# A change to a kernel

A Trainium2 kernel in raw Bass. Each change is traced through the code before it is run; then its result is given, and at the end why.

## The inputs

From the reference program:

~~~python
kernel_name = 'mk_conv_seq_d2_conv_nchw256_r2_99af2b'
~~~

The reference program's inputs, by name, type and shape:

~~~text
x: float32 [16, 128, 32, 32]
L0_conv_conv_w: float32 [128, 128]
L0_conv_bn_gamma: float32 [128]
L0_conv_bn_beta: float32 [128]
L0_conv_convW_w: float32 [128, 256, 3, 3]
L0_conv_convW_b: float32 [128]
L0_conv_bnW_gamma: float32 [128]
L0_conv_bnW_beta: float32 [128]
L1_conv_W: float32 [128, 128]
L1_conv_b: float32 [128]
~~~

## The kernel

This version passes the check below. Parts that the changes do not touch are left out, as marked.

~~~python
import concourse.bass as bass
from concourse import mybir
from contextlib import ExitStack
def wavelet_conv_median_kernel(nc, x, w1_t, w3_t, w2_t, vectors, out):
    fp32 = mybir.dt.float32
    fp32r = mybir.dt.float32r
    ALU = mybir.AluOpType
    ACT = mybir.ActivationFunctionType
    IMAGES, CH, H, W = x.shape
    PIX = H * W
    HALF = PIX // 2
    BANDS = 4
    BAND = PIX // BANDS
    DIAG = BANDS - 1
    BANK = 512
    BH, BW = H // 2, W // 2
    KY = KX = 3
    PITCH = W + 1
    COLS = H * PITCH + 1
    ROWS = H + 1
    EPS = 1e-5
    LOW = -1.0e30
    PAIRS = IMAGES // 2
    R_HALF, X_HALF = 0, 1
    WARM_UP, KEEP_WARM = 8, 30
    FILLS = {n: 1 for n in range(6, 16)}
    PRE = (2, 3)
    SPLIT = tuple(range(4, IMAGES))
    BY_DVE = (0, 2)
    BY_POOL = tuple(n for n in range(IMAGES) if n not in BY_DVE)
    SUMMED = (1, 3, 7, 9, 12)
    OWN = [n for n in range(IMAGES) if n not in SUMMED]
    BN3_AT, FINISH_AT = 11, (15, 17, 19, 21, 23, 25, 27, 29)
    HALVED = (0, 1)
    UNITS = [(n, row, rows) for n in range(IMAGES)
             for row, rows in (((0, H // 2), (H // 2, H // 2)) if n in HALVED else ((0, H),))]
    PARTS_ALL = 2 * len(UNITS)
    def last_unit(n):
        return max(u for u, unit in enumerate(UNITS) if unit[0] == n)
    x_img = x.rearrange("n c h w -> c n (h w)")
    out_img = out.rearrange("n c h w -> c n (h w)")
    ctx = ExitStack()
    with ctx:
        def sb(name, shape, dt=fp32):
            return ctx.enter_context(nc.sbuf_tensor(name, shape, dt))
        def sem(name):
            return ctx.enter_context(nc.semaphore(name))
        def at(ap, off, dims):
            return bass.AP(ap.tensor, ap.offset + off, [list(ap.ap[0])] + [list(d) for d in dims])
        y = sb("y", [CH, (IMAGES * ROWS + 1) * W])
        z = sb("z", [CH, IMAGES, PIX])
        raw_place = sb("raw_place", [CH, PIX])
        xu03 = [sb(f"xu03_{k}", [CH, PIX]) for k in range(2)]
        ru12 = [sb(f"ru12_{k}", [CH, PIX]) for k in range(2)]
        ru03 = [sb(f"ru03_{k}", [CH, PIX]) for k in range(2)]
        x_hi, x_lo = (sb(n, [CH, PIX], fp32r) for n in ("x_hi", "x_lo"))
        taps_hi, taps_lo = (sb(n, [CH, 2 * KY * CH], fp32r) for n in ("taps_hi", "taps_lo"))
        UP = BW + 1
        ODD = H * UP
        eo = sb("eo", [CH, 2 * H * UP + 1])
        wt = sb("wt", [CH, 2 * KY * KX * CH])
        v1 = sb("v1", [CH, 2 * KY * CH])
        w1 = sb("w1", [CH, CH])
        w2 = sb("w2", [CH, CH])
        p_kept = [sb(f"p_kept{k}", [CH, BANK]) for k in range(2)]
        sorted_cols = sb("sorted_cols", [CH, 3 * COLS])
        col_lo, col_mid, col_hi = (sorted_cols[:, k * COLS:(k + 1) * COLS] for k in range(3))
        odd_rows = [sorted_cols[:, k * HALF:(k + 1) * HALF] for k in range(2)]
        outer_taps = sorted_cols[:, PIX:PIX + 2 * KY * CH]
# ... lines 70 to 85 left out
        zeros = sb("zeros", [CH, CH], mybir.dt.bfloat16)
        zero_cols = at(zeros[:, :], 0, [[0, BANK // CH], [1, CH]])
        singles = sb("singles", [CH, 19])
        (abs_g3, neg_abs_g3, signed_b, beta_bias2, y_total, sq_total, mean3, off3, neg_off3, sq_eps3, var3, sd3, r3, newton3,
         scale3, neg_scale3, shift3, shift3_bias2, mid3) = (singles[:, k:k + 1] for k in range(19))
        conv_ps = ctx.enter_context(nc.psum_tensor("conv_ps", [CH, 2, PIX], fp32))
        one_ps = ctx.enter_context(nc.psum_tensor("one_ps", [CH, 2, PIX], fp32))
        tmp1, tmp2 = one_ps[:, 0, :], one_ps[:, 1, :]
        x_in = [sem(f"x_in{n}") for n in range(IMAGES)]
        raw_in = [sem(f"raw_in{k}") for k in range(2)]
        hi_taps_made = sem("hi_taps_made")
        lo_taps_made = sem("lo_taps_made")
        x_hi_made = sem("x_hi_made")
        x_lo_made = sem("x_lo_made")
        vec_in = sem("vec_in")
        w1_in = sem("w1_in")
        w2_in = sem("w2_in")
        w3_in = [sem(f"w3_in{k}") for k in range(2)]
        pads_set = sem("pads_set")
        w1_halved = sem("w1_halved")
        xu12_by_dve = sem("xu12_by_dve")
        xu12_by_pool = sem("xu12_by_pool")
        z_made = sem("z_made")
        odd_kept = sem("odd_kept")
        bands_made = sem("bands_made")
# ... lines 111 to 128 left out
        ru12_made = sem("ru12_made")
# ... lines 130 to 133 left out
        xu03_made = sem("xu03_made")
        x_edges_made = sem("x_edges_made")
        p_done = sem("p_done")
        q_done = sem("q_done")
        p_copied = sem("p_copied")
        seeded = sem("seeded")
        y_done = sem("y_done")
# ... lines 141 to 157 left out
        out_ready = sem("out_ready")
        out_sent = sem("out_sent")
        def slot(n):
            first = n * (ROWS * W) + W
            return y[:, first:first + PIX]
        def zslot(n):
            return z[:, n, :]
        def even_rows(ap):
            return at(ap, 0, [[HALF, 2], [2 * BW, BH], [1, BW]])
        def other_rows(ap):
            return at(ap, BW, [[HALF, 2], [2 * BW, BH], [1, BW]])
        def raw(n):
            return ru03[1] if n == 1 else raw_place
        def fl(t):
            return t.bitcast(fp32)
        def mid_taps(half):
            return at(wt[:, :], (half * KY * KX + 1) * CH, [[KX * CH, KY], [1, CH]])
        def tap_part(t, b):
            return at(t[:, :], b * KY * CH, [[CH, KY], [1, CH]])
        def whole_taps(b):
            return at(v1[:, :], X_HALF * KY * CH, [[CH, KY], [1, CH]]) if b == 0 else mid_taps(X_HALF)
        def wait_xu12(engine, n):
            if n in BY_DVE:
                engine.wait_ge(xu12_by_dve, BY_DVE.index(n) + 1)
            else:
                engine.wait_ge(xu12_by_pool, BY_POOL.index(n) + 1)
        def make_xu12(v, n):
            e, o = at(zslot(n), 0, [[2, HALF]]), at(zslot(n), 1, [[2, HALF]])
            v.tensor_tensor(slot(n)[:, 0:HALF], e, o, ALU.add)
            return v.tensor_tensor(slot(n)[:, HALF:PIX], e, o, ALU.subtract)
        def make_ru12(v, n):
            a_v = at(zslot(n), 0, [[HALF, 2], [BW, BH], [1, BW]])
            h_d = at(zslot(n), BAND, [[HALF, 2], [BW, BH], [1, BW]])
            v.tensor_tensor(even_rows(ru12[n % 2][:, :]), a_v, h_d, ALU.add)
            return v.tensor_tensor(other_rows(ru12[n % 2][:, :]), a_v, h_d, ALU.subtract)
        block = ctx.enter_context(nc.Block())
        @block.sync
        def _(sp):
            sp.dma_start(w1[:, :], w1_t).then_inc(w1_in, 16)
            w3_cols = w3_t.rearrange("c t o -> c (t o)")
            for n in range(IMAGES):
                sp.dma_start(zslot(n), x_img[:, n, :]).then_inc(x_in[n], 16)
                if n == 5:
                    sp.dma_start(vec[:, :], vectors).then_inc(vec_in, 16)
                if n in (5, 9):
                    half = X_HALF if n == 5 else R_HALF
                    cols = slice(half * KY * KX * CH, (half + 1) * KY * KX * CH)
                    sp.dma_start(wt[:, cols], w3_cols[:, cols]).then_inc(w3_in[half], 16)
            sp.dma_start(w2[:, :], w2_t).then_inc(w2_in, 16)
            for n in range(IMAGES):
                if n >= 2:
                    sp.wait_ge(raw_in[n % 2], 16 * (n // 2))
                    sp.wait_ge(xu03_made, n if n > 2 else 1)
                    sp.wait_ge(x_edges_made, n if n > 2 else 1)
                sp.dma_start(raw(n)[:, :], x_img[:, n, :]).then_inc(raw_in[n % 2], 16)
            for n in range(IMAGES - 1):
                if n in SUMMED:
                    sp.wait_ge(out_by_pool, SUMMED.index(n) + 1)
                else:
                    sp.wait_ge(out_ready, OWN.index(n) + 1)
                sp.dma_start(out_img[:, n, :], slot(n)).then_inc(out_sent, 16)
            for part in range(2):
                sp.wait_ge(out_ready, len(OWN) + part)
                half = slice(part * HALF, (part + 1) * HALF)
                sp.dma_start(out_img[:, IMAGES - 1, half], slot(IMAGES - 1)[:, half]).then_inc(out_sent, 16)
            sp.wait_ge(out_sent, 16 * (IMAGES + 1))
        @block.gpsimd
        def _(pool):
            G = nc.gpsimd
            G.memset(at(y[:, :], 0, [[ROWS * W, IMAGES + 1], [1, W]]), LOW)
            G.memset(at(eo[:, :], BW, [[UP, H]]), 0.0)
            G.memset(at(eo[:, :], ODD, [[UP, H]]), 0.0).then_inc(pads_set, 1)
            def mix_taps(half, count):
                pool.wait_ge(w3_in[half], 16)
                row = [[KX * CH, KY], [1, CH]]
                left, mid, right = (at(wt[:, :], (half * KY * KX + kx) * CH, row) for kx in range(KX))
                dense = [[CH, KY], [1, CH]]
                outer = at(outer_taps, half * KY * CH, dense)
                G.tensor_tensor(outer, left, right, ALU.add).then_inc(outer_summed, 1)
                pool.wait_ge(outer_summed, count)
                G.tensor_tensor(at(v1[:, :], half * KY * CH, dense), mid, outer, ALU.add).then_inc(v1_mixed, 1)
                pool.wait_ge(v1_mixed, count)
                return G.tensor_tensor(mid, mid, outer, ALU.subtract)
            for n in BY_POOL:
                pool.wait_ge(x_in[n], 16)
                make_xu12(G, n).then_inc(xu12_by_pool, 1)
                if n == min(FILLS) - 1:
                    mix_taps(X_HALF, 1).then_inc(x_taps_mixed, 1)
            mix_taps(R_HALF, 2).then_inc(taps_mixed, 1)
            def make_xu03(n):
                k = n % 2
                pool.wait_ge(raw_in[k], 16 * (n // 2 + 1))
                if n >= 2:
                    pool.wait_ge(y_done, 2 * (last_unit(n - 2) + 1))
                r = raw(n)[:, :]
                G.tensor_tensor(at(xu03[k][:, :], 1, [[BW, H], [1, BW - 1]]), at(r, 1, [[W, H], [2, BW - 1]]),
                                at(r, 3, [[W, H], [2, BW - 1]]), ALU.subtract)
                G.tensor_tensor(at(xu03[k][:, :], HALF, [[BW, H], [1, BW - 1]]), at(r, 2, [[W, H], [2, BW - 1]]),
                                at(r, 0, [[W, H], [2, BW - 1]]), ALU.subtract).then_inc(xu03_made, 1)
            def make_ru03(n):
                k = n % 2
                pool.wait_ge(ru12_made, n + 1)
                u1, u2 = (at(ru12[k][:, :], off, [[BW, H], [1, BW]]) for off in (0, HALF))
                even = at(eo[:, :], 0, [[UP, H], [1, BW]])
                right = at(eo[:, :], 1, [[UP, H], [1, BW]])
                left = at(eo[:, :], ODD, [[UP, H], [1, BW]])
                odd = at(eo[:, :], ODD + 1, [[UP, H], [1, BW]])
                if n > 0:
                    pool.wait_ge(ru03_made, n)
                G.tensor_tensor(even, u1, u2, ALU.add)
                G.tensor_tensor(odd, u1, u2, ALU.subtract).then_inc(eo_made, 1)
                pool.wait_ge(eo_made, n + 1)
                if n >= 2:
                    pool.wait_ge(rows_read, last_unit(n - 2) + 1)
                G.tensor_tensor(at(ru03[k][:, :], 0, [[BW, H], [1, BW]]), left, odd, ALU.subtract)
                G.tensor_tensor(at(ru03[k][:, :], HALF, [[BW, H], [1, BW]]), right, even, ALU.subtract).then_inc(ru03_made, 1)
            def make_lo(n):
                pool.wait_ge(x_hi_made, SPLIT.index(n) + 1)
                G.tensor_tensor(x_lo[:, :], slot(n), fl(x_hi[:, :]), ALU.subtract).then_inc(x_lo_made, 1)
            pool.wait_ge(pads_set, 1)
            for n in range(2):
                make_xu03(n)
            pool.wait_ge(x_edges_made, 2)
            for n in range(2):
                make_ru03(n)
            for b in range(2):
                pool.wait_ge(hi_taps_made, b + 1)
                G.tensor_tensor(tap_part(taps_lo, b), whole_taps(b), tap_part(fl(taps_hi), b), ALU.subtract).then_inc(lo_taps_made, 1)
            for n in range(2, IMAGES):
                if n > 3:
                    pool.wait_ge(mids_read, last_unit(n - 3) + 1)
                pool.wait_ge(bands_normed, n + 1)
                pool.wait_ge(q_done, last_unit(n - 2) + 1)
                pool.wait_ge(ru03_made, n - 1)
                make_ru12(G, n).then_inc(ru12_made, 1)
                if n in SPLIT:
                    make_lo(n)
                make_ru03(n)
                make_xu03(n)
            def map_x1(n):
                G.tensor_scalar(slot(n), slot(n), scale3[:, :], shift3_bias2[:, :], ALU.mult, ALU.add).then_inc(x1_by_pool, 1)
            pool.wait_ge(bn3_ready, 1)
            def corners_of_halves(n, count):
                for b in range(2):
                    pool.wait_ge(half_normed, count + b)
                    G.memset(at(zslot(n), b * (H - 1) * W, [[W - 1, 2]]), 0.0).then_inc(half_ready, 1)
            corners_of_halves(0, 1)
            map_x1(0)
            for n in range(1, IMAGES - 1):
                pool.wait_ge(med_normed, n)
                G.memset(at(zslot(n), 0, [[(H - 1) * W, 2], [W - 1, 2]]), 0.0).then_inc(med_ready, 1)
                if n in OWN:
                    map_x1(n)
                if n - 3 in SUMMED:
                    pool.wait_ge(x1_by_act, SUMMED.index(n - 3) + 1)
                    pool.wait_ge(mix_kept, SUMMED.index(n - 3) + 1)
                    G.tensor_tensor(slot(n - 3), slot(n - 3), zslot(n - 3), ALU.add).then_inc(out_by_pool, 1)
            map_x1(IMAGES - 1)
            if IMAGES - 4 in SUMMED:
                pool.wait_ge(x1_by_act, len(SUMMED))
                pool.wait_ge(mix_kept, len(SUMMED))
                G.tensor_tensor(slot(IMAGES - 4), slot(IMAGES - 4), zslot(IMAGES - 4), ALU.add).then_inc(out_by_pool, 1)
            corners_of_halves(IMAGES - 1, 3)
        @block.tensor
        def _(pe):
            def bank(u, b):
                return conv_ps[:, u % 2, b * BANK:(b + 1) * BANK]
            def through_w1(n):
                wait_xu12(pe, n)
                if n >= 2:
                    pe.wait_ge(bands_made, n - 1)
                for b in range(2):
                    mm = nc.tensor.matmul(one_ps[:, n % 2, b * BANK:(b + 1) * BANK], w1[:, :],
                                          slot(n)[:, b * BANK:(b + 1) * BANK], start=True, stop=True)
                mm.then_inc(z_made, 1)
            def taps(half, kx, ky):
                if kx is None:
                    return v1[:, (half * KY + ky) * CH:(half * KY + ky + 1) * CH]
                col = (half * KY * KX + ky * KX + kx) * CH
                return wt[:, col:col + CH]
            KY_ORDER = (1, 0, 2)
            def product(u, b, half, kx, plane, ky, start=False, stop=False, onto=False):
                n, row, rows = UNITS[u]
                dy = ky - 1
                r0, r1 = max(row, -dy), min(row + rows, H - dy)
                return nc.tensor.matmul(bank(u, b)[:, (r0 - row) * BW:(r1 - row) * BW], taps(half, kx, ky),
                                        plane[:, (r0 + dy) * BW:(r1 + dy) * BW], start=start, stop=stop, skip_group_check=onto)
            def planes(pair_of_planes):
                return pair_of_planes[:, 0:HALF], pair_of_planes[:, HALF:PIX]
            def pq_of_x(u, b, ky):
                plane = planes(slot(UNITS[u][0]))[b]
                product(u, b, X_HALF, (None, 1)[b], plane, ky, start=ky == KY_ORDER[0])
            def split_products(u, b, part, parts_taps, start=False, stop=False):
                for ky in KY_ORDER:
                    dy = ky - 1
                    r0, r1 = max(0, -dy), min(H, H - dy)
                    col = (b * KY + ky) * CH
                    mm = nc.tensor.matmul(bank(u, b)[:, r0 * BW:r1 * BW], parts_taps[:, col:col + CH],
                                          part[:, b * HALF + (r0 + dy) * BW:b * HALF + (r1 + dy) * BW],
                                          start=start and ky == KY_ORDER[0], stop=stop and ky == KY_ORDER[-1])
                return mm
            def split_pq(u, b, done):
                n = UNITS[u][0]
                pe.wait_ge(x_hi_made, SPLIT.index(n) + 1)
                split_products(u, b, x_hi, taps_hi, start=True)
                if n == SPLIT[0]:
                    pe.wait_ge(lo_taps_made, b + 1)
                split_products(u, b, x_hi, taps_lo)
                if b == 0:
                    pe.wait_ge(ru12_made, n + 1)
                for ky in KY_ORDER:
                    product(u, b, R_HALF, (None, 1)[b], planes(ru12[n % 2][:, :])[b], ky)
                pe.wait_ge(x_lo_made, SPLIT.index(n) + 1)
                split_products(u, b, x_lo, taps_hi, stop=True).then_inc(done, 1)
            def pq_of_r(u, b, done):
                plane = planes(ru12[UNITS[u][0] % 2][:, :])[b]
                onto = UNITS[u][0] in PRE
                for ky in KY_ORDER:
                    mm = product(u, b, R_HALF, (None, 1)[b], plane, ky, stop=ky == KY_ORDER[-1] and not onto, onto=onto)
                mm.then_inc(done, 1)
            def fill_bank(u, b):
                rest = slice(UNITS[u][2] * BW, BANK)
                nc.tensor.matmul(bank(u, b)[:, rest], zeros[:, :], at(zeros[:, :], 0, [[0, (BANK - UNITS[u][2] * BW) // CH], [1, CH]]),
                                 start=False, stop=False, skip_group_check=True)
            def pq(u):
                for b, done in enumerate((p_done, q_done)):
                    pe.wait_ge(squares_summed, 2 * (u - 2) + b + 1)
                    if UNITS[u][0] in SPLIT:
                        split_pq(u, b, done)
                        continue
                    if UNITS[u][0] in PRE:
                        pe.wait_ge(pre_put, 2 * PRE.index(UNITS[u][0]) + b + 1)
                    else:
                        for ky in KY_ORDER:
                            pq_of_x(u, b, ky)
                    if u + 2 < len(UNITS) and UNITS[u + 2][0] in PRE and UNITS[u][2] < H:
                        fill_bank(u, b)
                    if b == 0:
                        pe.wait_ge(ru12_made, UNITS[u][0] + 1)
                    pq_of_r(u, b, done)
            def outputs(u):
                n = UNITS[u][0]
                pe.wait_ge(seeded, u + 1)
                pe.wait_ge(xu03_made, n + 1)
                pe.wait_ge(x_edges_made, n + 1)
                for b in range(2):
                    for ky in KY_ORDER:
                        product(u, b, X_HALF, (0, 2)[b], planes(xu03[n % 2][:, :])[b], ky, onto=True)
                    if b == 0:
                        pe.wait_ge(ru03_made, n + 1)
                    for ky in KY_ORDER:
                        mm = product(u, b, R_HALF, (0, 2)[b], planes(ru03[n % 2][:, :])[b], ky, onto=True)
                    mm.then_inc(y_done, 1)
            pe.wait_ge(warm, 1)
            for _ in range(WARM_UP):
                nc.tensor.matmul(conv_ps[:, 0, 0:BANK], zeros[:, :], zero_cols, start=True, stop=True)
            pe.wait_ge(w1_halved, 1)
            early = [(u, b, ky) for u in range(2) for b in range(2) for ky in KY_ORDER]
            for n in range(IMAGES):
                through_w1(n)
                if n == min(FILLS):
                    pe.wait_ge(taps_halved, 2)
                for _ in range(FILLS.get(n, 0)):
                    pq_of_x(*early.pop(0))
            for u, b, ky in early:
                pq_of_x(u, b, ky)
            for i, n in enumerate(PRE):
                pe.wait_ge(bands_made, IMAGES - 1 + i)
                for b in range(2):
                    for ky in KY_ORDER:
                        dy = ky - 1
                        r0, r1 = max(0, -dy), min(H, H - dy)
                        mm = nc.tensor.matmul(one_ps[:, i, b * BANK + r0 * BW:b * BANK + r1 * BW], taps(X_HALF, (None, 1)[b], ky),
                                              planes(slot(n))[b][:, (r0 + dy) * BW:(r1 + dy) * BW],
                                              start=ky == KY_ORDER[0], stop=ky == KY_ORDER[-1])
                mm.then_inc(pre_done, 1)
            pe.wait_ge(taps_mixed, 1)
            pe.wait_ge(first_sums_made, 1)
            pq_of_r(0, 0, p_done)
            pe.wait_ge(ru12_made, 1)
            pq_of_r(0, 1, q_done)
            for b, done in enumerate((p_done, q_done)):
# ... lines 440 to 445 left out
            def mix(n, k):
                if 0 < n < IMAGES - 1:
                    pe.wait_ge(med_ready, n)
                for b in range(2):
                    if n in (0, IMAGES - 1):
                        pe.wait_ge(half_ready, (1 if n == 0 else 3) + b)
                    half = slice(b * BANK, (b + 1) * BANK)
                    mm = nc.tensor.matmul(conv_ps[:, k, half], w2[:, :], zslot(n)[:, half], start=True, stop=True)
                    if b == 1 or n == IMAGES - 1:
                        mm.then_inc(mix_done, 1)
            other = len(UNITS) % 2
            pe.wait_ge(squares_summed, PARTS_ALL - 2)
# ... lines 458 to 470 left out
        def _(act):
            S = nc.scalar
            act.wait_ge(w1_in, 16)
            S.mul(w1[:, :], w1[:, :], 0.5).then_inc(w1_halved, 1)
            def keep_odd(n):
                act.wait_ge(z_made, n + 1)
                if n >= 2:
                    act.wait_ge(bands_made, n - 1)
                S.activation(at(odd_rows[n % 2], 0, [[BAND, 2], [BW, BH], [1, BW]]), other_rows(one_ps[:, n % 2, :]),
                             ACT.Identity).then_inc(odd_kept, 1)
            def diag_sums(src, shape, group, first=False):
                total, squares = (t[:, group:group + 1] for t in (diag_sum, diag_sq))
                if not first:
                    act.wait_ge(diag_summed, 2 * group)
                S.activation(at(unread, 0, shape), src, ACT.Identity, accum_out=total).then_inc(diag_summed, 1)
                if first:
                    act.wait_ge(diag_summed, 1)
                    S.mul(diag_neg_shift[:, :], total, -1.0 / (2 * BAND)).then_inc(diag_shift_set, 1)
                    act.wait_ge(diag_shift_set, 1)
                S.activation(at(unread, HALF, shape), src, ACT.Square, bias=diag_neg_shift[:, :], accum_out=squares).then_inc(diag_summed, 1)
            def pair_diag_sums(p):
                act.wait_ge(bands_made, 2 * p + 2)
                two = z[:, 2 * p:2 * p + 2, :].rearrange("c a q -> c (a q)")
                diag_sums(at(two, DIAG * BAND, [[PIX, 2], [1, BAND]]), [[BAND, 2], [1, BAND]], p, p == 0)
            for n in range(IMAGES):
                keep_odd(n)
                if n == min(FILLS) - 1:
                    act.wait_ge(x_taps_mixed, 1)
                    mid = at(wt[:, :], (X_HALF * KY * KX + 1) * CH, [[KX * CH, KY], [1, CH]])
                    S.mul(v1[:, X_HALF * KY * CH:2 * KY * CH], v1[:, X_HALF * KY * CH:2 * KY * CH], 0.5).then_inc(taps_halved, 1)
                    S.mul(mid, mid, 0.5).then_inc(taps_halved, 1)
                if n >= 3 and n % 2:
                    pair_diag_sums((n - 3) // 2)
            for i in range(2):
                n = IMAGES - 2 + i
                act.wait_ge(bands_made, n + 1)
                diag_sums(z[:, n, DIAG * BAND:PIX], [[1, BAND]], PAIRS - 1 + i)
            def norm_bands(n):
                for b in range(BANDS):
                    band = zslot(n)[:, b * BAND:(b + 1) * BAND]
                    ins = S.activation(band, band, ACT.Relu, bias=bn1[:, 5, b:b + 1], scale=bn1[:, 4, b:b + 1])
                    if n == 0 and b == 1:
                        ins.then_inc(first_pair_normed, 1)
                ins.then_inc(bands_normed, 1)
            def x_edges(n):
                k = n % 2
                act.wait_ge(raw_in[k], 16 * (n // 2 + 1))
                if n >= 2:
                    act.wait_ge(y_done, 2 * (last_unit(n - 2) + 1))
                S.mul(at(xu03[k][:, :], 0, [[HALF + BW - 1, 2], [BW, H]]), at(raw(n)[:, :], 1, [[W - 3, 2], [W, H]]),
                      -1.0).then_inc(x_edges_made, 1)
            def round_x(n):
                if n != SPLIT[0]:
                    act.wait_ge(q_done, last_unit(SPLIT[SPLIT.index(n) - 1]) + 1)
                S.activation(x_hi[:, :], slot(n), ACT.Identity).then_inc(x_hi_made, 1)
            act.wait_ge(var1_ready, 1)
            S.sqrt(bn1[:, 1, :], bn1[:, 0, :]).then_inc(sd1_ready, 1)
            for n in range(2):
                x_edges(n)
            act.wait_ge(taps_halved, 2)
            for b in range(2):
                S.activation(tap_part(taps_hi, b), whole_taps(b), ACT.Identity).then_inc(hi_taps_made, 1)
            act.wait_ge(bn1_ready, 1)
            for n in range(2):
                norm_bands(n)
            def keep_p(u):
                cols = UNITS[u][2] * BW
                act.wait_ge(p_done, u + 1)
                if u >= 2:
                    act.wait_ge(seeded, u - 1)
                S.activation(p_kept[u % 2][:, 0:cols], conv_ps[:, u % 2, 0:cols], ACT.Identity).then_inc(p_copied, 1)
            def keep_y(u, b):
                n, row, rows = UNITS[u]
                part, cols = 2 * u + b, rows * BW
                src = conv_ps[:, u % 2, b * BANK:b * BANK + cols]
                act.wait_ge(y_done, part + 1)
                S.activation(at(slot(n), row * W + b, [[2, cols]]), src, ACT.Identity, scale=sgn[:, :],
                             accum_out=y_sum[:, part:part + 1]).then_inc(y_kept, 1)
                if part == 0:
                    act.wait_ge(y_kept, 1)
                    S.mul(neg_shift[:, :], y_sum[:, 0:1], -1.0 / cols).then_inc(shift_set, 1)
                    act.wait_ge(shift_set, 1)
                S.activation(src, src, ACT.Square, bias=neg_shift[:, :], scale=sgn[:, :],
                             accum_out=y_sq[:, part:part + 1]).then_inc(squares_summed, 1)
            act.wait_ge(sgn_ready, 1)
            for u in range(2):
                keep_p(u)
            for i, n in enumerate(PRE):
                act.wait_ge(pre_done, i + 1)
                S.activation(slot(n), one_ps[:, i, :], ACT.Identity).then_inc(pre_kept, 1)
            norm_bands(2)
            def put_early(u, b):
                n = UNITS[u][0]
                act.wait_ge(pre_kept, PRE.index(n) + 1)
                act.wait_ge(squares_summed, 2 * (u - 2) + b + 1)
                S.activation(conv_ps[:, u % 2, b * BANK:(b + 1) * BANK], slot(n)[:, b * BANK:(b + 1) * BANK],
                             ACT.Identity).then_inc(pre_put, 1)
            for u in range(len(UNITS)):
                n, row, rows = UNITS[u]
                for b in range(2):
                    keep_y(u, b)
                    if u + 2 < len(UNITS) and UNITS[u + 2][0] in PRE:
                        put_early(u + 2, b)
                if u + 2 < len(UNITS):
                    keep_p(u + 2)
                if u == last_unit(n):
                    if n + 2 < IMAGES:
                        x_edges(n + 2)
                    if n + 3 < IMAGES:
                        norm_bands(n + 3)
                if u + 2 < len(UNITS) and UNITS[u + 2][0] + 1 in SPLIT and u + 2 == last_unit(UNITS[u + 2][0]) and u > 1:
                    round_x(UNITS[u + 2][0] + 1)
            act.wait_ge(var3_ready, 1)
            S.sqrt(sd3[:, :], var3[:, :]).then_inc(sd3_ready, 1)
            act.wait_ge(bn3_ready, 1)
            def norm_median(n):
                act.wait_ge(med_made, n + 1)
                if n in (0, IMAGES - 1):
                    for b in range(2):
                        half = z[:, n, b * BANK:(b + 1) * BANK]
                        S.activation(half, half, ACT.Relu, bias=shift3[:, :], scale=scale3[:, :]).then_inc(half_normed, 1)
                    return
                S.activation(zslot(n), zslot(n), ACT.Relu, bias=shift3[:, :], scale=scale3[:, :]).then_inc(med_normed, 1)
            for n in range(IMAGES):
                norm_median(n)
                if n in SUMMED:
                    S.activation(slot(n), slot(n), ACT.Relu, bias=shift3[:, :], scale=scale3[:, :]).then_inc(x1_by_act, 1)
                if n - 2 in SUMMED:
                    act.wait_ge(mix_done, n - 1)
                    S.activation(zslot(n - 2), conv_ps[:, n % 2, :], ACT.Identity, bias=cb2).then_inc(mix_kept, 1)
        @block.vector
        def _(dve):
            count = [0]
            def after(back=0):
                dve.wait_ge(dve_done, count[0] - back)
            def step(ins):
                count[0] += 1
                ins.then_inc(dve_done, 1)
            def chain(*args, op):
                step(op(*args))
                after()
            V = nc.vector
            V.memset(zeros[:, :], 0.0).then_inc(warm, 1)
            def split_x(n):
                dve.wait_ge(x_in[n], 16)
                make_xu12(V, n).then_inc(xu12_by_dve, 1)
            def bands(n):
                dve.wait_ge(odd_kept, n + 1)
                even = even_rows(one_ps[:, n % 2, :])
                odd = at(odd_rows[n % 2], 0, [[BAND, 2], [BW, BH], [1, BW]])
                V.tensor_tensor(at(zslot(n), 0, [[HALF, 2], [BW, BH], [1, BW]]), even, odd, ALU.add)
                V.tensor_tensor(at(zslot(n), BAND, [[HALF, 2], [BW, BH], [1, BW]]), even, odd, ALU.subtract).then_inc(bands_made, 1)
            def pair_stats(p, b):
                dve.wait_ge(bands_made, 2 * p + 2)
                two = z[:, 2 * p:2 * p + 2, :].rearrange("c a q -> c (a q)")
                step(V.bn_stats(stats1[:, b, p, :], at(two, b * BAND, [[PIX, 2], [1, BAND]])))
            def image_stats(n, group):
                dve.wait_ge(bands_made, n + 1)
                for b in range(DIAG):
                    step(V.bn_stats(stats1[:, b, group, :], z[:, n, b * BAND:(b + 1) * BAND]))
# ... lines 631 to 648 left out
            def aggregate(b):
                step(V.bn_aggr(mv1[:, b, :], stats1[:, b, :, :].rearrange("c a s -> c (a s)")))
# ... lines 651 to 691 left out
            def seed_even(u):
                cols = UNITS[u][2] * BW
                p_bank, q_bank = (conv_ps[:, u % 2, b * BANK:b * BANK + cols] for b in range(2))
                dve.wait_ge(p_copied, u + 1)
                dve.wait_ge(q_done, u + 1)
                V.tensor_tensor(p_bank, p_kept[u % 2][:, 0:cols], q_bank, ALU.add)
            def seed_odd(u):
                cols = UNITS[u][2] * BW
                q_bank = conv_ps[:, u % 2, BANK:BANK + cols]
                V.tensor_tensor(q_bank, p_kept[u % 2][:, 0:cols], q_bank, ALU.subtract).then_inc(seeded, 1)
            def median(n, kept, pair0=0, pairs=BH, step=step, early=None, late=None):
                r0, nr = 2 * pair0, 2 * pairs
                first = n * (ROWS * W) + r0 * W
                top = y[:, first:first + (nr + 2) * W]
                dve.wait_ge(y_kept, kept)
                even = at(top, W, [[2 * W, pairs], [1, W]])
                odd = at(top, 2 * W, [[2 * W, pairs], [1, W]])
                third = at(top, 0, [[2 * W, pairs], [3 * W, 2], [1, W]])
                def sorted_rows(off):
                    return at(tmp1, off, [[W, pairs], [1, W]])
                def twice(off):
                    return at(tmp1, off, [[W, pairs], [0, 2], [1, W]])
                def cols(t):
                    return at(t, r0 * PITCH + 1, [[2 * PITCH, pairs], [PITCH, 2], [1, W]])
                def highs():
                    return at(zslot(n), r0 * W, [[W, nr], [1, W]])
                step(V.tensor_tensor(sorted_rows(0), even, odd, ALU.min))
                V.tensor_tensor(sorted_rows(HALF), even, odd, ALU.max).then_inc(rows_read, 1)
                after()
                step(V.tensor_tensor(cols(col_mid), twice(0), third, ALU.max))
                if n > 0:
                    dve.wait_ge(med_made, n)
                step(V.tensor_tensor(cols(col_lo), twice(0), third, ALU.min))
                dve.wait_ge(rows_read, kept // 2)
                step(V.tensor_tensor(cols(col_hi), twice(HALF), third, ALU.max))
                after(2)
                step(V.tensor_tensor(cols(col_mid), twice(HALF), cols(col_mid), ALU.min))
                def pair(t, k):
                    return at(t, r0 * PITCH + 1 + k, [[PITCH, nr], [2, BW]])
                def outer(t):
                    return at(t, r0 * PITCH, [[PITCH, nr], [2, BW], [3, 2]])
                def both(off):
                    return at(tmp1, off, [[BW, nr], [1, BW], [0, 2]])
                def padded(t):
                    return at(t, r0 * PITCH + 1, [[PITCH, nr], [2, BW], [1, 2]])
                def body(t):
                    return at(t, r0 * PITCH + 1, [[PITCH, nr], [1, W]])
                p1 = at(tmp1, 0, [[BW, nr], [1, BW]])
                p2 = at(tmp1, HALF, [[BW, nr], [1, BW]])
                dense3 = at(tmp2, 0, [[W, nr], [2, BW], [1, 2]])
                dense = at(tmp2, 0, [[W, nr], [1, W]])
                after(2)
                step(V.tensor_tensor(p1, pair(col_lo, 0), pair(col_lo, 1), ALU.max))
                after(1)
                step(V.tensor_tensor(p2, pair(col_hi, 0), pair(col_hi, 1), ALU.min))
                after(1)
                step(V.tensor_tensor(dense3, both(0), outer(col_lo), ALU.max))
                after(1)
                step(V.tensor_tensor(at(zslot(n), r0 * W, [[W, nr], [2, BW], [1, 2]]), both(HALF), outer(col_hi), ALU.min))
                after(1)
                step(V.tensor_tensor(p1, pair(col_mid, 0), pair(col_mid, 1), ALU.min))
                after(1)
                V.tensor_tensor(p2, pair(col_mid, 0), pair(col_mid, 1), ALU.max).then_inc(mids_read, 1)
                if early is not None:
                    seed_even(early)
                    seed_odd(early)
                after(1)
                step(V.tensor_tensor(body(col_lo), dense, highs(), ALU.min))
                dve.wait_ge(mids_read, kept // 2)
                step(V.tensor_tensor(padded(col_hi), both(HALF), outer(col_mid), ALU.min))
                after(1)
# ... lines 763 to 780 left out
            EARLY, LATE = {}, {}
# ... lines 782 to 784 left out
            def medians(pieces, step=step):
                for n, pair0, pairs, u in pieces:
                    ins = median(n, 2 * (u + 1), pair0, pairs, step, EARLY.get(u), LATE.get(u))
                    if pair0 + pairs == BH:
                        ins.then_inc(med_made, 1)
                    else:
                        step(ins)
# ... lines 792 to 802 left out
            def second_batch_norm():
                dve.wait_ge(squares_summed, PARTS_ALL)
                N = IMAGES * PIX
# ... lines 806 to 827 left out
            def finish(n, first=0, count=PIX, part=0):
                dve.wait_ge(x1_by_pool, OWN.index(n) + 1)
                dve.wait_ge(mix_done, n + 1 + part)
                v = slot(n)[:, first:first + count]
                V.scalar_tensor_tensor(v, v, cb2, conv_ps[:, n % 2, first:first + count], ALU.max, ALU.add).then_inc(out_ready, 1)
# ... lines 833 to 836 left out
            def step_and_more(ins):
                step(ins)
                done[0] += 1
                if done[0] in place:
                    place.pop(done[0])()
# ... lines 842 to 848 left out
def kernel(**inputs):
# ... lines 850 to 866 left out
    aps = [nc.dram_tensor(k, v.shape, mybir.dt.from_np(v.dtype), kind="ExternalInput").ap() for k, v in arrays.items()]
    shape = arrays["x"].shape
    out = nc.dram_tensor("out", shape, mybir.dt.float32, kind="ExternalOutput").ap()
# ... lines 870 to 873 left out
~~~

## The check

Each version is built for the chip and then run in the instruction-level simulator with its race detector on. The run must end, and the outputs must be finite and agree with the reference within bounds. A version can fail by a data race, a semaphore race, a deadlock, NaN or inf, wrong values, a read of memory that it has not written, or a refusal by the build. The simulator fills memory that was never written with NaN and refuses most reads of bytes that still belong to an earlier tile.

## Change 1, to the kernel above

~~~diff
--- before.py
+++ after.py
@@ -26,6 +26,7 @@
     FILLS = {n: 1 for n in range(6, 16)}
     PRE = (2, 3)
     SPLIT = tuple(range(4, IMAGES))
+    SPLIT0 = tuple(range(4, IMAGES))
     BY_DVE = (0, 2)
     BY_POOL = tuple(n for n in range(IMAGES) if n not in BY_DVE)
     SUMMED = (1, 3, 7, 9, 12)
@@ -49,11 +50,12 @@
             return bass.AP(ap.tensor, ap.offset + off, [list(ap.ap[0])] + [list(d) for d in dims])
         y = sb("y", [CH, (IMAGES * ROWS + 1) * W])
         z = sb("z", [CH, IMAGES, PIX])
-        raw_place = sb("raw_place", [CH, PIX])
         xu03 = [sb(f"xu03_{k}", [CH, PIX]) for k in range(2)]
         ru12 = [sb(f"ru12_{k}", [CH, PIX]) for k in range(2)]
         ru03 = [sb(f"ru03_{k}", [CH, PIX]) for k in range(2)]
         x_hi, x_lo = (sb(n, [CH, PIX], fp32r) for n in ("x_hi", "x_lo"))
+        u0_hi, u0_lo = x_hi[:, 0:HALF], x_lo[:, 0:HALF]
+        w0_hi, w0_lo = (sb(n, [CH, KY * CH], fp32r) for n in ("w0_hi", "w0_lo"))
         taps_hi, taps_lo = (sb(n, [CH, 2 * KY * CH], fp32r) for n in ("taps_hi", "taps_lo"))
         UP = BW + 1
         ODD = H * UP
@@ -95,6 +97,11 @@
         raw_in = [sem(f"raw_in{k}") for k in range(2)]
         hi_taps_made = sem("hi_taps_made")
         lo_taps_made = sem("lo_taps_made")
+        w0_hi_made = sem("w0_hi_made")
+        w0_lo_made = sem("w0_lo_made")
+        u0_hi_made = sem("u0_hi_made")
+        u0_lo_made = sem("u0_lo_made")
+        highs_read = sem("highs_read")
         x_hi_made = sem("x_hi_made")
         x_lo_made = sem("x_lo_made")
         vec_in = sem("vec_in")
@@ -167,7 +174,11 @@
         def other_rows(ap):
             return at(ap, BW, [[HALF, 2], [2 * BW, BH], [1, BW]])
         def raw(n):
-            return ru03[1] if n == 1 else raw_place
+            return ru03[n][:, :] if n < 2 else zslot(n)
+        def outer_left_taps():
+            return at(wt[:, :], X_HALF * KY * KX * CH, [[KX * CH, KY], [1, CH]])
+        def w0_part(t):
+            return at(t[:, :], 0, [[CH, KY], [1, CH]])
         def fl(t):
             return t.bitcast(fp32)
         def mid_taps(half):
@@ -207,9 +218,8 @@
             for n in range(IMAGES):
                 if n >= 2:
                     sp.wait_ge(raw_in[n % 2], 16 * (n // 2))
-                    sp.wait_ge(xu03_made, n if n > 2 else 1)
-                    sp.wait_ge(x_edges_made, n if n > 2 else 1)
-                sp.dma_start(raw(n)[:, :], x_img[:, n, :]).then_inc(raw_in[n % 2], 16)
+                    sp.wait_ge(ru12_made, n + 1)
+                sp.dma_start(raw(n), x_img[:, n, :]).then_inc(raw_in[n % 2], 16)
             for n in range(IMAGES - 1):
                 if n in SUMMED:
                     sp.wait_ge(out_by_pool, SUMMED.index(n) + 1)
@@ -249,23 +259,25 @@
                 pool.wait_ge(raw_in[k], 16 * (n // 2 + 1))
                 if n >= 2:
                     pool.wait_ge(y_done, 2 * (last_unit(n - 2) + 1))
-                r = raw(n)[:, :]
+                r = raw(n)
                 G.tensor_tensor(at(xu03[k][:, :], 1, [[BW, H], [1, BW - 1]]), at(r, 1, [[W, H], [2, BW - 1]]),
                                 at(r, 3, [[W, H], [2, BW - 1]]), ALU.subtract)
                 G.tensor_tensor(at(xu03[k][:, :], HALF, [[BW, H], [1, BW - 1]]), at(r, 2, [[W, H], [2, BW - 1]]),
                                 at(r, 0, [[W, H], [2, BW - 1]]), ALU.subtract).then_inc(xu03_made, 1)
-            def make_ru03(n):
+            even = at(eo[:, :], 0, [[UP, H], [1, BW]])
+            right = at(eo[:, :], 1, [[UP, H], [1, BW]])
+            left = at(eo[:, :], ODD, [[UP, H], [1, BW]])
+            odd = at(eo[:, :], ODD + 1, [[UP, H], [1, BW]])
+            def make_eo(n):
                 k = n % 2
                 pool.wait_ge(ru12_made, n + 1)
                 u1, u2 = (at(ru12[k][:, :], off, [[BW, H], [1, BW]]) for off in (0, HALF))
-                even = at(eo[:, :], 0, [[UP, H], [1, BW]])
-                right = at(eo[:, :], 1, [[UP, H], [1, BW]])
-                left = at(eo[:, :], ODD, [[UP, H], [1, BW]])
-                odd = at(eo[:, :], ODD + 1, [[UP, H], [1, BW]])
                 if n > 0:
                     pool.wait_ge(ru03_made, n)
                 G.tensor_tensor(even, u1, u2, ALU.add)
                 G.tensor_tensor(odd, u1, u2, ALU.subtract).then_inc(eo_made, 1)
+            def make_ru03(n):
+                k = n % 2
                 pool.wait_ge(eo_made, n + 1)
                 if n >= 2:
                     pool.wait_ge(rows_read, last_unit(n - 2) + 1)
@@ -274,15 +286,22 @@
             def make_lo(n):
                 pool.wait_ge(x_hi_made, SPLIT.index(n) + 1)
                 G.tensor_tensor(x_lo[:, :], slot(n), fl(x_hi[:, :]), ALU.subtract).then_inc(x_lo_made, 1)
+            def make_u0_lo(n):
+                pool.wait_ge(highs_read, last_unit(n - 1) + 1)
+                pool.wait_ge(u0_hi_made, SPLIT0.index(n) + 1)
+                G.tensor_tensor(u0_lo, xu03[n % 2][:, 0:HALF], fl(u0_hi), ALU.subtract).then_inc(u0_lo_made, 1)
             pool.wait_ge(pads_set, 1)
             for n in range(2):
                 make_xu03(n)
             pool.wait_ge(x_edges_made, 2)
             for n in range(2):
+                make_eo(n)
                 make_ru03(n)
             for b in range(2):
                 pool.wait_ge(hi_taps_made, b + 1)
                 G.tensor_tensor(tap_part(taps_lo, b), whole_taps(b), tap_part(fl(taps_hi), b), ALU.subtract).then_inc(lo_taps_made, 1)
+            pool.wait_ge(w0_hi_made, 1)
+            G.tensor_tensor(w0_part(w0_lo), outer_left_taps(), w0_part(fl(w0_hi)), ALU.subtract).then_inc(w0_lo_made, 1)
             for n in range(2, IMAGES):
                 if n > 3:
                     pool.wait_ge(mids_read, last_unit(n - 3) + 1)
@@ -290,10 +309,14 @@
                 pool.wait_ge(q_done, last_unit(n - 2) + 1)
                 pool.wait_ge(ru03_made, n - 1)
                 make_ru12(G, n).then_inc(ru12_made, 1)
+                make_eo(n)
                 if n in SPLIT:
                     make_lo(n)
                 make_ru03(n)
                 make_xu03(n)
+                if n - 1 in SPLIT0:
+                    make_u0_lo(n - 1)
+            make_u0_lo(IMAGES - 1)
             def map_x1(n):
                 G.tensor_scalar(slot(n), slot(n), scale3[:, :], shift3_bias2[:, :], ALU.mult, ALU.add).then_inc(x1_by_pool, 1)
             pool.wait_ge(bn3_ready, 1)
@@ -395,18 +418,37 @@
                     if b == 0:
                         pe.wait_ge(ru12_made, UNITS[u][0] + 1)
                     pq_of_r(u, b, done)
+            def u0_products(u, part, parts_taps):
+                n, row, rows = UNITS[u]
+                for ky in KY_ORDER:
+                    dy = ky - 1
+                    r0, r1 = max(row, -dy), min(row + rows, H - dy)
+                    mm = nc.tensor.matmul(bank(u, 0)[:, (r0 - row) * BW:(r1 - row) * BW], parts_taps[:, ky * CH:(ky + 1) * CH],
+                                          part[:, (r0 + dy) * BW:(r1 + dy) * BW], start=False, stop=False, skip_group_check=True)
+                return mm
             def outputs(u):
                 n = UNITS[u][0]
                 pe.wait_ge(seeded, u + 1)
                 pe.wait_ge(xu03_made, n + 1)
                 pe.wait_ge(x_edges_made, n + 1)
                 for b in range(2):
-                    for ky in KY_ORDER:
-                        product(u, b, X_HALF, (0, 2)[b], planes(xu03[n % 2][:, :])[b], ky, onto=True)
+                    rounded = b == 0 and n in SPLIT0
+                    if rounded:
+                        if n == SPLIT0[0]:
+                            pe.wait_ge(w0_lo_made, 1)
+                        pe.wait_ge(u0_hi_made, SPLIT0.index(n) + 1)
+                        u0_products(u, u0_hi, w0_hi)
+                        u0_products(u, u0_hi, w0_lo)
+                    else:
+                        for ky in KY_ORDER:
+                            product(u, b, X_HALF, (0, 2)[b], planes(xu03[n % 2][:, :])[b], ky, onto=True)
                     if b == 0:
                         pe.wait_ge(ru03_made, n + 1)
                     for ky in KY_ORDER:
                         mm = product(u, b, R_HALF, (0, 2)[b], planes(ru03[n % 2][:, :])[b], ky, onto=True)
+                    if rounded:
+                        pe.wait_ge(u0_lo_made, SPLIT0.index(n) + 1)
+                        mm = u0_products(u, u0_lo, w0_hi)
                     mm.then_inc(y_done, 1)
             pe.wait_ge(warm, 1)
             for _ in range(WARM_UP):
@@ -517,11 +559,13 @@
                 act.wait_ge(raw_in[k], 16 * (n // 2 + 1))
                 if n >= 2:
                     act.wait_ge(y_done, 2 * (last_unit(n - 2) + 1))
-                S.mul(at(xu03[k][:, :], 0, [[HALF + BW - 1, 2], [BW, H]]), at(raw(n)[:, :], 1, [[W - 3, 2], [W, H]]),
+                S.mul(at(xu03[k][:, :], 0, [[HALF + BW - 1, 2], [BW, H]]), at(raw(n), 1, [[W - 3, 2], [W, H]]),
                       -1.0).then_inc(x_edges_made, 1)
             def round_x(n):
                 if n != SPLIT[0]:
-                    act.wait_ge(q_done, last_unit(SPLIT[SPLIT.index(n) - 1]) + 1)
+                    act.wait_ge(q_done, last_unit(n - 1) + 1)
+                    if n - 2 in SPLIT0:
+                        act.wait_ge(y_done, 2 * last_unit(n - 2) + 1)
                 S.activation(x_hi[:, :], slot(n), ACT.Identity).then_inc(x_hi_made, 1)
             act.wait_ge(var1_ready, 1)
             S.sqrt(bn1[:, 1, :], bn1[:, 0, :]).then_inc(sd1_ready, 1)
@@ -530,6 +574,7 @@
             act.wait_ge(taps_halved, 2)
             for b in range(2):
                 S.activation(tap_part(taps_hi, b), whole_taps(b), ACT.Identity).then_inc(hi_taps_made, 1)
+            S.activation(w0_part(w0_hi), outer_left_taps(), ACT.Identity).then_inc(w0_hi_made, 1)
             act.wait_ge(bn1_ready, 1)
             for n in range(2):
                 norm_bands(n)
@@ -569,17 +614,26 @@
                 n, row, rows = UNITS[u]
                 for b in range(2):
                     keep_y(u, b)
+                    if b == 0 and n + 2 in SPLIT and n in SPLIT0:
+                        round_x(n + 2)
                     if u + 2 < len(UNITS) and UNITS[u + 2][0] in PRE:
                         put_early(u + 2, b)
                 if u + 2 < len(UNITS):
                     keep_p(u + 2)
                 if u == last_unit(n):
+                    if n + 1 in SPLIT0:
+                        if n + 2 < IMAGES:
+                            act.wait_ge(p_done, last_unit(n + 2) + 1)
+                        else:
+                            act.wait_ge(p_done, len(UNITS))
+                        act.wait_ge(xu03_made, n + 2)
+                        S.activation(u0_hi, xu03[(n + 1) % 2][:, 0:HALF], ACT.Identity).then_inc(u0_hi_made, 1)
                     if n + 2 < IMAGES:
                         x_edges(n + 2)
                     if n + 3 < IMAGES:
                         norm_bands(n + 3)
-                if u + 2 < len(UNITS) and UNITS[u + 2][0] + 1 in SPLIT and u + 2 == last_unit(UNITS[u + 2][0]) and u > 1:
-                    round_x(UNITS[u + 2][0] + 1)
+                    if n + 3 in SPLIT and n + 1 not in SPLIT0:
+                        round_x(n + 3)
             act.wait_ge(var3_ready, 1)
             S.sqrt(sd3[:, :], var3[:, :]).then_inc(sd3_ready, 1)
             act.wait_ge(bn3_ready, 1)
@@ -743,10 +797,10 @@
                 after(2)
                 step(V.tensor_tensor(p1, pair(col_lo, 0), pair(col_lo, 1), ALU.max))
                 after(1)
-                step(V.tensor_tensor(p2, pair(col_hi, 0), pair(col_hi, 1), ALU.min))
-                after(1)
+                V.tensor_tensor(p2, pair(col_hi, 0), pair(col_hi, 1), ALU.min).then_inc(highs_read, 1)
+                after()
                 step(V.tensor_tensor(dense3, both(0), outer(col_lo), ALU.max))
-                after(1)
+                dve.wait_ge(highs_read, kept // 2)
                 step(V.tensor_tensor(at(zslot(n), r0 * W, [[W, nr], [2, BW], [1, 2]]), both(HALF), outer(col_hi), ALU.min))
                 after(1)
                 step(V.tensor_tensor(p1, pair(col_mid, 0), pair(col_mid, 1), ALU.min))
~~~

### Trace

1. Hunks in order.
- `SPLIT0` = images 4..15.
- `raw_place` (4 KiB) goes; `w0_hi`, `w0_lo` (1.5 KiB each) come; `u0_hi`, `u0_lo` alias the first halves of `x_hi`, `x_lo`. Five semaphores are added.
- `raw(n)` becomes `ru03[n]` for n<2, else `zslot(n)`; tap helpers are added.
- SP now waits `ru12_made >= n+1` before each raw load, in place of `xu03_made` and `x_edges_made`.
- Pool: `make_eo` splits off from `make_ru03`; `make_u0_lo` and the `w0_lo` subtract are new.
- PE: the b=0, kx=0 x product becomes hi*hi, hi*lo, lo*hi for `SPLIT0`.
- Act: `round_x` moves and gains a `y_done` wait; `w0_hi` and `u0_hi` are made.
- DVE: the `p2` min of the highs signals `highs_read` instead of being a `step`.

2. Numbers. PIX=1024, HALF=512, H=W=32, IMAGES=16 from `FILLS` and the bank layout. Units 0,1 are image 0, units 2,3 image 1, and image n>=2 is unit n+2; 18 units. Space shrinks by 1 KiB. `w0_*` are SBUF fp32r, legal for Act, Pool and PE as `taps_*` are.

3. Raw loads into `zslot(n)`. Does the DMA meet a reader of the bands? `make_ru12(G, n)` is the last band reader and signals `ru12_made` n+1, after `bands_normed` n+1. Closed. Does the median overwrite raw too soon? It waits `y_kept`, which follows `y_done`, and `outputs` waits `xu03_made >= n+1` and `x_edges_made >= n+1`. Closed. `raw(0)` in `ru03[0]` is overwritten by `make_ru03(0)` only after `pool.wait_ge(x_edges_made, 2)`. What `unread` names is left out, so an alias with `ru03[0]` cannot be judged.

4. Taps. `outer_left_taps` starts at 9*CH with step 3*CH; `taps(X_HALF, 0, ky)` is (9+3ky)*CH. They match. PE waits `w0_lo_made` at image 4, and that follows `w0_hi_made`.

5. `x_hi` by hand. `round_x(4)` runs at u=3, `round_x(5)` at u=4, `round_x(6)` inside u=6 after b=0, and so on to `round_x(15)` at image 13. Each image occurs once. Image 6: `q_done >= 8` frees the second half from image 5; `y_done >= 13` frees the first half from `u0` of image 4. `u0_hi(4)` at u=5 waits `p_done >= 8`, so image 5's b=0 products have read `x_hi` and `x_lo`. `make_lo(6)` follows `x_hi_made` 3, hence `y_done` 13. These overlays are ordered.

6. Deadlock around image n. Pool iteration n+1 makes ru12, eo, lo, ru03 and xu03 of n+1, then waits `u0_hi_made` of n. Act gives that at image n-1's end, after `p_done` of n+1, which needs only `ru12_made` and `x_lo_made` already given. `highs_read` of n-1 needs `y_kept` of n-1, already given. `outputs(n)` then proceeds. This assumes PE issues pq of n+1 before outputs of n; that loop is in the left-out lines 440 to 445. `x_edges(n+2)` needs ru12 of n+2, which `keep_p` needed already. The start also closes: `norm_bands(2)` precedes the unit loop, so `ru12_made` 3 is reachable.

7. DVE. After `p2`, `after()` covers `p1`; `dve.wait_ge(highs_read, kept // 2)` covers `p2`, one increment per unit. The later `after(1)` before rewriting `p1` still covers `dense3`. Each median now has one `step` fewer, and `step_and_more` keys `place` on that count, with `FINISH_AT` up to 29. The total and the leftovers are in left-out lines, so this stays open.

8. `u0_hi(n+1)` reads `xu03[(n+1) % 2][:, 0:HALF]`. Two engines write those bytes: Pool the columns from 1, and Act column 0 by `S.mul(at(xu03[k][:, :], 0, [[HALF + BW - 1, 2], [BW, H]]), ...)`. Pool's part is covered by `act.wait_ge(xu03_made, n + 2)`. Is Act's own write known to be complete? No `x_edges_made` wait stands before the read. The Bass rules ask for same-engine waits, and the Trainium skill's VectorE page says same-engine read-after-write is unsafe without a semaphore, with a stale ScalarE accumulator result measured; it adds that one intervening DVE op removed the stale read on silicon. The kernel itself waits on its own engine's semaphores at a distance: `pre_kept`, `taps_halved`, and Pool's `pads_set`.

9. Middle trip n=3, u=5. `x_edges(4)` was issued at the end of u=4. `keep_y(5,0)` comes later on Act and signals `squares_summed` 11; `pq(7)` waits for 11; `p_done` 8 follows and Act waits for it. By ScalarE's strict FIFO this chain returns to Act from an instruction after `x_edges(4)`, so it is ordered. The same chain holds through n=13: `p_done` 18 needs `squares_summed` 31, after `x_edges(14)` at u=14.

10. Last trip n=14, u=16, reading the edges of image 15. `x_edges(15)` was issued at the end of u=15. The `else` branch waits `p_done >= 18`, but unit 17's P needed `squares_summed` only up to 31, signalled by `keep_y(15,0)`, and `x_hi_made` 12, signalled by `round_x(15)`, both before `x_edges(15)`. Other waits in between:
- `y_done` 33 and 34 need `x_edges_made` 15 (image 14), `seeded` 17 and `u0_lo_made` of 14. The last goes back to `u0_hi(14)`, also before `x_edges(15)`.
- `xu03_made` 16 needs raw 15 and `y_done` 32.
- `keep_p(18)` does not exist, and neither do a further `x_edges` or `norm_bands`.
- `seeded` 17 needs `p_copied` 17 and `q_done` 17. A median before it can await at most `y_kept` 32, also signalled before `x_edges(15)`.

Between the write of column 0 and its read stand only the four unwaited-for activations of `keep_y(16, 0)` and `keep_y(16, 1)`. Nothing orders the pair.

11. Remaining. Pool's read of the same column in `make_u0_lo(15)` waits `u0_hi_made` 12, after `x_edges(15)` in Act's FIFO. The overwrites of `xu03` wait `y_done` of two images back, which covers both new readers.

12. Weighing. The unordered Act write and read of `xu03[1]` column 0 for image 15 is present on every schedule and is ranked first. The step count against `FINISH_AT` (a possible hang) and the identity of `unread` are open and rank behind. Values would probably be right in time order, so the race detector is the likely reporter. The doubt is whether it demands a semaphore across four intervening activations; the kernel's own distant self-waits suggest that it does. The forecast is a data race.

Verdict before the run: it fails with a data race (chance of passing: 29 in 100).

### Result

The version failed with a data race.

~~~text
RaceCondition: Single-core race (core 0)
READ(xu03_1) without proper synchronization with prior op WRITE(xu03_1) which is Activation instruction #234, but this READ is only synchronized with Activation instructions through #233.
Prior Instruction I-2080 : ACT Activation wait:S[y_done]>=32 out=[dt.float32@xu03_1_set:[[1024, 128], [527, 2], [16, 32]]] in=[dt.float32@z_set+15361:[[16384, 128], [29, 2], [32, 32]], 0, -1, 0] func=ActivationFunctionType.Identity  update:S[x_edges_made]++1
Current Instruction I-2089 : ACT Activation wait:S[xu03_made]>=16 out=[dt.float32r@x_hi_set:[[1024, 128], [1, 512]]] in=[dt.float32@xu03_1_set:[[1024, 128], [1, 512]], 0, 1, 0] func=ActivationFunctionType.Identity  update:S[u0_hi_made]++1
~~~

## Trying a fix

Steps 8 and 10 found it: #234 is `x_edges(15)`, which writes column 0 of `xu03_1` and raises `x_edges_made`; the reader is `u0_hi` of image 15, ordered only through #233. The new read needs its own wait for `x_edges_made` to reach n + 2.

~~~diff
--- before.py
+++ after.py
@@ -628,4 +628,5 @@
                             act.wait_ge(p_done, len(UNITS))
                         act.wait_ge(xu03_made, n + 2)
+                        act.wait_ge(x_edges_made, n + 2)
                         S.activation(u0_hi, xu03[(n + 1) % 2][:, 0:HALF], ACT.Identity).then_inc(u0_hi_made, 1)
                     if n + 2 < IMAGES:
~~~

`x_edges` runs once per image in order, so count n + 2 includes image n+1, whose `x_edges` was issued a whole image earlier on Act; for image 15 the count is 16. The wait therefore cannot block. No space or count changes. The left-out tail is the main risk: each median has one `step` fewer, and `FINISH_AT` reaches 29, so a missed finish could still hang. The fault came late, after nearly all images had passed, which favours a pass. Chance of passing: 83 in 100.

The patched version passed the check.

The pass confirms that the wait on `x_edges_made` satisfies the race detector and that the run ends with right values; the patched version was not run on a chip. It cures the fault: Act now reads the edge column after a count that its writer raises. For images 4 to 14 the order already existed, so the wait adds none there. Nothing of the change is given up, and the feared hang over `FINISH_AT` did not appear.

## Why change 1 failed

Issue order on ScalarE does not synchronize a read with ScalarE's own earlier write: the message decides this. Before the change these lines were safe because no Act instruction read `xu03`; PE, the reader, waits for `x_edges_made` in `outputs`. Chip harm is unclear and not run: four `keep_y` activations stand between, and the one-op observation is for DVE.

The trace in hindsight. The forecast of a data race was right. Step 10 decided it by running the last trip, and step 9 correctly explains why images 4 to 14 stay clean. Steps 3, 6 and 7 left open the identity of `unread`, the PE issue loop, and the `step` count against `FINISH_AT`; step 12 ranked two of these behind as possible faults. The patched version keeps all three unchanged and passes, so the check finds no fault there. Step 12 guessed, from the kernel's own distant self-waits, that the checker would want a semaphore across four activations; the message settles that. Two side remarks are too wide: step 1 has SP wait for `ru12_made` before each raw load, but the wait stands only under `if n >= 2`; and step 6 says that `p_done` of n+1 needs only `ru12_made` and `x_lo_made`, but `pq` also waits for `squares_summed`, whose count `keep_y` of image n-1 gives at b=0, earlier on Act. Neither changes the forecast.

To carry over. When a new read takes a buffer filled by two engines, look for a wait, direct or through a chain of other engines, that orders it after each writer, the reader's own engine included. Where only a loop-carried wait orders one of them, run the last trip, because a clamped target such as `len(UNITS)` may already be met.
